# A change to a kernel

A Trainium2 kernel in raw Bass. Each change is traced through the code before it is run; then its result is given, and at the end why.

## The inputs

The reference program's inputs, by name, type and shape:

~~~text
x: float32 [64, 32, 256]
ctx_1024: float32 [64, 257, 256]
L0_xattn_Wq: float32 [256, 256]
L0_xattn_bq: float32 [256]
L0_xattn_Aq: float32 [8, 256]
L0_xattn_Bq: float32 [256, 8]
L0_xattn_Wk: float32 [256, 256]
L0_xattn_bk: float32 [256]
L0_xattn_Ak: float32 [8, 256]
L0_xattn_Bk: float32 [256, 8]
L0_xattn_Wv: float32 [256, 256]
L0_xattn_bv: float32 [256]
L0_xattn_Av: float32 [8, 256]
L0_xattn_Bv: float32 [256, 8]
L0_xattn_Wo: float32 [256, 256]
L0_xattn_bo: float32 [256]
L0_xattn_Ao: float32 [8, 256]
L0_xattn_Bo: float32 [256, 8]
L0_attn_ln1_g: float32 [256]
L0_attn_ln1_b: float32 [256]
L0_attn_ln2_g: float32 [256]
L0_attn_ln2_b: float32 [256]
L0_attn_tm_mu_k: float32 [256]
L0_attn_tm_mu_v: float32 [256]
L0_attn_tm_mu_r: float32 [256]
L0_attn_time_decay: float32 [256]
L0_attn_time_first: float32 [256]
L0_attn_Wk: float32 [256, 256]
L0_attn_Wv: float32 [256, 256]
L0_attn_Wr: float32 [256, 256]
L0_attn_Wo: float32 [256, 256]
L0_attn_router_w: float32 [256, 8]
L0_attn_cm_mu_k: float32 [8, 256]
L0_attn_cm_mu_r: float32 [8, 256]
L0_attn_eWk: float32 [8, 256, 512]
L0_attn_eWv: float32 [8, 512, 256]
L0_attn_eWr: float32 [8, 256, 256]
L0_ffn_w1s: float32 [256, 1024]
L0_ffn_w2s: float32 [256, 1024]
L0_ffn_w3s: float32 [1024, 256]
L0_ffn_W1: float32 [8, 256, 1024]
L0_ffn_W2: float32 [8, 256, 1024]
L0_ffn_W3: float32 [8, 1024, 256]
L0_ffn_Wg: float32 [256, 8]
~~~

## The kernel

This version passes the check below. Parts that the changes do not touch are left out, as marked.

~~~python
from contextlib import ExitStack
import concourse.bass as bass
from concourse import mybir
P = 128
F32 = mybir.dt.float32
BF16 = mybir.dt.bfloat16
I32 = mybir.dt.int32
U32 = mybir.dt.uint32
ALU = mybir.AluOpType
ACT = mybir.ActivationFunctionType
AX = mybir.AxisListType.X
EPS = 1e-5
# ... lines 13 to 16 left out
def need(eng, sem, value):
    if not isinstance(value, int) or value > 0:
        eng.wait_ge(sem, value)
EARLY = 2 + 2 + 2 * 256
LATE = 2 * 8 + 6 + 12 + 32 + 2 * 256
def perceiver_block(nc, x_in, ctx_n, ctx_t, w_att, lora, early_in, late_in, w_mix,
                    w_moe, w1s, w2s, w3s, W1, W2, W3, Wg, out):
    BATCH, S, D = x_in.shape
    KD = D // P
    G = BATCH * S // P
    BG = P // S
    TC = 2
    TL = TC * P + 1
    KW = TL + S
    R = lora.shape[0]
    E = Wg.shape[1]
# ... lines 33 to 36 left out
    TOK = BATCH * S
    SP1 = S + 1
# ... lines 39 to 42 left out
    with cx, nc.allow_non_contiguous_dma(reason="per-channel vectors, one element a partition"):
        def sb(name, shape, dt=F32, where=cx):
            return where.enter_context(nc.sbuf_tensor(name, shape, dt))
# ... lines 46 to 57 left out
        a_x2 = sb("a_x2", [P, G, D])
        xz = sb("xz", [P, G, D])
        iota_e = sb("iota_e", [P, E])
        tile_lo = sb("tile_lo", [P, G])
        NT1 = (2 * TOK - E) // P + E
        iota_t = sb("iota_t", [P, NT1])
        ws12 = a_x2[:].rearrange("p c d -> p (c d)").rearrange("p (i k h) -> p i k h", i=2, k=KD)
        r2_w = sb("r2_w", [P, KD, E])
        before_m = sb("before_m", [P, P], BF16)
        ones_m = sb("ones_m", [P, P], BF16)
        ones_e = sb("ones_e", [P, E])
        logits2, hot2 = sb("logits2", [P, G, E]), sb("hot2", [P, G, E])
        top2, at2 = sb("top2", [P, 2, 8]), sb("at2", [P, G, 8], U32)
        mask2 = sb("mask2", [P, G, E], BF16)
# ... lines 72 to 81 stand in the diff
        gate = sb("gate", [P, 2, G])
        t_w = sb("t_w", [P, 4, KD, D])
        ws3 = t_w[:].rearrange("p i k d -> p (i k d)").rearrange("p (f d) -> p f d", d=D)
        late = sb("late", [P, LATE])
        r_w = late[:, 0:16].rearrange("p (k e) -> p k e", e=E)
        mu = late[:, 16:22].rearrange("p (i k) -> p i k", k=KD)
        g1, b1, wd, u_c, g2_c, b2_c = (late[:, 22 + 2 * i:24 + 2 * i] for i in range(6))
        cm_mu = late[:, 34:34 + 2 * E * KD].rearrange("p (i e k) -> p i e k", i=2, k=KD)
        g2, b2 = (late[:, 66 + D * i:66 + D * (i + 1)] for i in range(2))
        wexp = sb("wexp", [P, KD])
        wneg = sb("wneg", [P, KD])
        e_room = sb("e_room", [P, KD])
        e_top = sb("e_top", [P, 1])
        r_low = sb("r_low", [P, 1])
        zero_rows = sb("zero_rows", [BATCH, D])
# ... lines 97 to 103 left out
        CAP_T = TOK // P
        T_ROWS = (E * CAP_T + E) * P
        logits = sb("logits", [P, G, E])
        top = sb("top", [P, G, 8])
        top_at = sb("top_at", [P, 2, 8], U32)
        hot = sb("hot", [P, G, 2, E])
        listed = sb("listed", [P, G, 2], U32)
# ... lines 111 to 113 left out
        earlier = sb("earlier", [P, 2, E], BF16)
        hot_rank = sb("hot_rank", [P, 2, E])
        rank = sb("rank", [P, 2])
        token = sb("token", [P, G, 2], I32)
        zero_tab = sb("zero_tab", [P, T_ROWS // P * 2], I32)
# ... lines 119 to 124 left out
        expert1, place1 = sb("expert1", [P, NT1], I32), sb("place1", [P, NT1], I32)
        pick = sb("pick", [P, NT1, 2], I32)
# ... lines 127 to 129 left out
        FLOATS_B = 10768
        arena_a = sb("arena_a", [P, FLOATS_A], F32, moe_scope)
        arena_b = sb("arena_b", [P, FLOATS_B], F32, moe_scope)
        class Carve:
            def __init__(self, arena, size, at=0):
                self.arena, self.size, self.at = arena, size, at
            def take(self, *shape):
                n = 1
                for d in shape:
                    n *= d
                lo, self.at = self.at, self.at + n
                assert self.at <= self.size, (self.at, self.size)
                flat = self.arena[:, lo:self.at]
                if len(shape) == 1:
                    return flat
                names = " ".join("abcd"[:len(shape)])
                return flat.rearrange(f"p ({names}) -> p {names}", **{"abcd"[i]: d for i, d in enumerate(shape)})
        N3 = 3
        in_a = Carve(arena_a, FLOATS_A)
        kT = [in_a.take(BG, KD, KW) for _ in range(N3)]
        ctx_sb = in_a.take(N3, BG * TC * D + D)
        KEY_F, VAL_F = BG * KD * KW, BG * TC * D + D
        assert in_a.at == N3 * (KEY_F + VAL_F) and N3 * KEY_F + VAL_F >= E * KD * FK
        early = in_a.take(EARLY)
        bq_c, bk_c = early[:, 0:KD], early[:, KD:2 * KD]
        bv_b, bo_b = early[:, 4:4 + D], early[:, 4 + D:4 + 2 * D]
        hn, v_own, o_nat = (in_a.take(2, D) for _ in range(3))
        hnT, qT, oT = (in_a.take(2, KD, P) for _ in range(3))
        prob = in_a.take(2, KW)
        probT = in_a.take(2, 3, P)
        w_T = in_a.take(4, KD, D)
        lora_sb = Carve(arena_b, FLOATS_B).take(8, D)[0:R]
        EI = 4
        in_b = Carve(arena_b, FLOATS_B)
        z_in = in_b.take(2, D)
        xn = [in_b.take(KD, BG, SP1) for _ in range(2)]
        pp, dk, e1b, e2b, e_in, evb, num, den, rw = (in_b.take(2, D) for _ in range(9))
        aa = in_b.take(2, D)
        z3, ei = in_b.take(2, D), in_b.take(EI, D)
        zT3 = in_b.take(2, KD, P)
        bb, er = in_b.take(D), in_b.take(2, D)
        rise, xm = in_b.take(KD, P), in_b.take(2, 3, KD, P)
        NM = 3
        in_a = Carve(arena_a, FLOATS_A)
        ewk_sb = in_a.take(E, KD * FK)
        ewv_sb = in_a.take(E, FKC * D)
        ewr_sb = xz[:].rearrange("p c d -> p (c d)").rearrange("p (e k) -> p e k", e=E)
        pair, y = in_a.take(NM, 2 * D), in_a.take(NM, D)
        wk_e = in_a.take(2, KD * FK)
        in_b = Carve(arena_b, FLOATS_B)
        prevT, diffT, xk, xr = (in_b.take(2, KD * P) for _ in range(4))
        assert in_b.at <= 4 * D + 2 * KD * BG * SP1 + 2 * D
        h_relu = sb("h_relu", [P, 2, FK], F32, moe_scope)
        hT = sb("hT", [P, 2, FK], F32, moe_scope)
        sig = sb("sig", [P, 2, D], F32, moe_scope)
        scratch = sb("scratch", [P, NT1 * E], F32, moe_scope)
        cmp_eg = scratch[:, 0:E * G].rearrange("p (e g) -> p e g", g=G)
        cmp_te = scratch[:].rearrange("p (t e) -> p t e", e=E)
        hot_moved = scratch[:, 0:2 * G * E].rearrange("p (g e) -> p g e", e=E)
        rows_e = nc.dram_tensor("rows_e", [BATCH * SP1, D], F32)
# ... lines 190 to 196 stand in the diff
            return (sem1(n) for n in names.split())
        ld_w, ld_e, ld_lora, ld_y = sems1("ld_w ld_e ld_lora ld_y")
        X_PARTS = ((0, 1), (1, 4), (4, 8), (8, 12), (12, 16))
        ld_x = [sem1(f"ld_x{i}") for i in range(len(X_PARTS))]
        ld_kt = [sem1(f"ld_kt{i}") for i in range(N3)]
        ld_ctx = [sem1(f"ld_ctx{i}") for i in range(N3)]
        po_id, dv_set, pe_lora, wneg_done, po_mix = sems1("po_id dv_set pe_lora wneg_done po_mix")
        pe_h, pe_q, pe_v, pe_s, pe_pt, pe_o, pe_ot, pe_w = sems1("pe_h pe_q pe_v pe_s pe_pt pe_o pe_ot pe_w")
        dv_st0, dv_xm, dv_v, dv_max, dv_o, dv_x1, dv_st1 = sems1("dv_st0 dv_xm dv_v dv_max dv_o dv_x1 dv_st1")
        ac_hn, ac_a, ac_h, ac_q, ac_exp, ac_pt, ac_ot = sems1("ac_hn ac_a ac_h ac_q ac_exp ac_pt ac_ot")
        po_r0, po_v1, po_r1, po_m1, po_r2, po_xb = sems1("po_r0 po_v1 po_r1 po_m1 po_r2 po_xb")
        ld_moe_r, ld_moe_k, ld_moe_v = sems1("ld_moe_r ld_moe_k ld_moe_v")
        ei_out = [sem1(f"ei_out{i}") for i in range(EI)]
        zero_out, zero_tab_out = sems1("zero_out zero_tab_out")
        pe_z, pe_k, pe_vv, pe_r, pe_x, pe_e, pe_l, pe_rank, pe_tot = sems1(
            "pe_z pe_k pe_vv pe_r pe_x pe_e pe_l pe_rank pe_tot")
        ac_zin, ac_xn, ac_eb, ac_e, ac_er, ac_z3, ac_zT, ac_lg = sems1(
            "ac_zin ac_xn ac_eb ac_e ac_er ac_z3 ac_zT ac_lg")
        dv_dk, dv_aa, dv_ev, dv_den2, dv_rw, dv_x2, dv_mv, dv_mask, dv_prod, dv_slot, dv_map = sems1(
            "dv_dk dv_aa dv_ev dv_den2 dv_rw dv_x2 dv_mv dv_mask dv_prod dv_slot dv_map")
        po_set, po_num, po_r3, po_ei, po_sum, po_tab = sems1(
            "po_set po_num po_r3 po_ei po_sum po_tab")
        m_pa, m_pr, m_ph, m_py, m_ap, m_asig, m_arelu, m_awk = sems1("m_pa m_pr m_ph m_py m_ap m_asig m_arelu m_awk")
        m_dd, m_dx, m_dsq, m_dy, m_mu, m_gap = sems1("m_dd m_dx m_dsq m_dy m_mu m_gap")
        m_got = [sem1(f"m_got{i}") for i in range(NM)]
        m_put = [sem1(f"m_put{i}") for i in range(NM)]
        m_x12, dv_map_a, dv_cnt_a, pe_tot_a, po_tab_a = sems1("m_x12 dv_map_a dv_cnt_a pe_tot_a po_tab_a")
        m_row, m_gate, m_token = sems1("m_row m_gate m_token")
# ... lines 225 to 232 left out
        TA = 9
        PICKED = ((0, 1), (1, 2), (2, 3), (3, 6), (6, TA), (TA, TA + 1), (TA + 1, TA + 2), (TA + 2, TA + 6), (TA + 6, TA + 15), (TA + 15, NT1))
        m_pick = [sem1(f"m_pick{i}") for i in range(len(PICKED))]
# ... lines 236 to 238 left out
        def of_seq(t):
            return t.rearrange("p (j s) -> p j s", s=S)
# ... lines 241 to 244 left out
        def picked_by(n):
            for i, (lo, hi) in enumerate(PICKED):
                if lo <= n < hi:
                    return m_pick[i], 16 * (hi - lo)
# ... lines 249 to 251 left out
        def moe_pick(sp, tiles):
            for n in tiles:
# ... lines 254 to 258 left out
                at = sp.value_load(place1[0:1, n:n + 1], min_val=0, max_val=T_ROWS // P - 1)
                sp.dma_start(pick[:, n], tab_e[bass.ds(at * P, P), :]).then_inc(picked_by(n)[0], 16)
        def moe_pool(pool):
            def gather(n):
# ... lines 263 to 265 left out
                        pool.wait_ge(ei_out[i], OUT_PER * len(range(i, G if n else CUT, EI)))
                if n == 0:
                    pool.wait_ge(zero_out, 16)
                    pool.wait_ge(dv_x1, G)
                e = pool.value_load(expert1[0:1, n:n + 1], min_val=0, max_val=E - 1)
                need(pool, m_dx, n - NM + 1)
                pool.wait_ge(*picked_by(n))
                nc.gpsimd.tensor_copy(mu_e[:, n % NM], cm_mu[:, :, e]).then_inc(m_mu, 1)
                rows = (CUT if n < TA else G) * BG * SP1 - 1
                for i in range(2):
                    nc.gpsimd.indirect_dma_start(out=pair[:, n % NM, i * D:(i + 1) * D], out_offset=None,
                                                 in_=rows_e.ap()[0:rows + 1, :],
                                                 in_offset=bass.IndirectOffsetOnAxis(ap=pick[:, n, i:i + 1], axis=0)
                                                 ).then_inc(m_got[n % NM], 16)
# ... lines 280 to 286 stand in the diff
                    gather(n)
                c = m - TA
                if 0 <= c < G:
                    if c == 0:
                        pool.wait_ge(dv_x2, G)
                        pool.wait_ge(ac_z3, G)
                    nc.gpsimd.tensor_tensor(x1[:, c], x1[:, c], a_x2[:, c], ALU.add).then_inc(m_x12, 1)
                if m == NT1 - NM:
                    second_constants()
            return gather, step
        def moe_tensor(pe):
            def turned(n):
                pe.wait_ge(m_got[n % NM], n // NM * 32 + 32)
                if n == 0:
# ... lines 301 to 317 left out
            def receptance(n):
                mapped(pe, n)
                e = pe.value_load(expert1[0:1, n:n + 1], min_val=0, max_val=E - 1)
# ... lines 321 to 329 left out
            def down(n):
                e = pe.value_load(expert1[0:1, n:n + 1], min_val=0, max_val=E - 1)
# ... lines 332 to 350 left out
        def moe_scalar(act):
            def copies(n):
# ... lines 353 to 361 left out
                e = act.value_load(expert1[0:1, n:n + 1], min_val=0, max_val=E - 1)
# ... lines 363 to 389 left out
        def moe_vector(dve):
            def row_numbers():
# ... lines 392 to 414 left out
                at = listed[:].rearrange("p g k -> p (g k)")
                nc.vector.tensor_tensor(lim_k[:], lim_k[:], at, ALU.is_gt)
# ... lines 417 to 456 left out
        def mix_sync(sp):
# ... lines 458 to 464 left out
            def store_normed(n):
                sp.wait_ge(po_ei, 2 * n + 2)
                for j in range(BG):
                    sp.dma_start(seqs_e[n * BG + j, 1:SP1], ei[j * S:(j + 1) * S, n % EI]).then_inc(ei_out[n % EI], 16)
            load_x(0)
            sp.dma_start(w_T.rearrange("p i k o -> p (i k o)"), w_att).then_inc(ld_w, 16)
            load_keys(0)
            load_x(1)
            load_keys(1)
            sp.dma_start(late[:], late_in).then_inc(ld_y, 16)
            sp.dma_start(t_w[:].rearrange("p i k o -> p (i k o)"), w_mix).then_inc(ld_y, 16)
            load_keys(2)
            load_x(2)
            for s in range(STEPS):
                n, g = s + N3, live(s - LAG - 4)
                if n in (5, 8):
                    load_x(3 if n == 5 else 4)
                if n < G:
                    load_keys(n)
                if s == 2:
# ... lines 485 to 492 stand in the diff
                    moe_pick(sp, range(TA))
            sp.dma_start(r2_w[:], Wg.rearrange("(k p) e -> p k e", p=P)).then_inc(ld_s, 16)
            moe_pick(sp, range(TA, NT1))
            sp.wait_ge(m_x12, G)
            for i, w in enumerate((w1s, w2s)):
                sp.dma_start(ws12[:, i], w.rearrange("(k p) h -> p k h", p=P)).then_inc(ld_s, 16)
            sp.dma_start(ws3, w3s.rearrange("(f p) d -> p f d", p=P)).then_inc(ld_s, 16)
        def mix_pool(pool):
            nc.gpsimd.memset(ident[:], 0.0)
            nc.gpsimd.memset(eps_pow[:], -0.5)
            pool.drain()
            nc.gpsimd.affine_select(out=ident[:], in_=ident[:], compare_op=ALU.not_equal, fill=1.0,
                                    base=0, pattern=[[-1, P]], channel_multiplier=1).then_inc(po_id, 1)
            pool.wait_ge(ld_e, 16)
            def time_mix_constants():
                pool.wait_ge(ld_y, 16 * 2)
                nc.gpsimd.memset(zero_rows[:], 0.0)
                nc.gpsimd.memset(zero_tab[:], 0)
# ... lines 511 to 520 left out
                nc.gpsimd.memset(w_tab[:].rearrange("p k (j s) -> p (k j) s", s=S)[:, :, S - 1:S], NEG).then_inc(po_mix, 1)
            def routing_constants():
# ... lines 523 to 527 left out
                nc.gpsimd.affine_select(out=before_m[:], in_=before_m[:], compare_op=ALU.is_gt, fill=0.0, base=0,
                                        pattern=[[1, P]], channel_multiplier=-1)
                nc.gpsimd.iota(iota_e[:], [[1, E]], base=0, channel_multiplier=0, allow_small_or_imprecise_dtypes=True)
                nc.gpsimd.iota(tile_lo[:], [[P, G]], base=0, channel_multiplier=0, allow_small_or_imprecise_dtypes=True)
                nc.gpsimd.iota(tile_hi[:], [[P, G]], base=P, channel_multiplier=0, allow_small_or_imprecise_dtypes=True)
                nc.gpsimd.memset(taken_a[:], 0.0)
                nc.gpsimd.iota(iota_t[:], [[1, NT1]], base=0, channel_multiplier=0, allow_small_or_imprecise_dtypes=True)
                for j in range(BG):
                    pool.drain()
                    nc.gpsimd.iota(token[j * S:(j + 1) * S], [[BG * SP1, G], [1, 2]], base=j * SP1, channel_multiplier=1)
# ... lines 538 to 541 left out
                nc.gpsimd.memset(dk.rearrange("p r (q s) -> p (r q) s", s=S)[:, :, 0:1], -NEG)
# ... lines 543 to 580 left out
                pool.wait_ge(dv_ev, n + 1)
                nc.gpsimd.tensor_tensor(num[:, n % 2], num[:, n % 2], aa[:, n % 2], ALU.add).then_inc(po_num, 1)
            def normed(n):
                pool.wait_ge(ac_z3, n + 1)
                need(pool, ei_out[n % EI], n // EI * OUT_PER)
                nc.gpsimd.tensor_tensor(ei[:, n % EI], z3[:, n % 2], g2, ALU.mult).then_inc(po_ei, 1)
                pool.wait_ge(po_ei, 2 * n + 1)
                nc.gpsimd.tensor_tensor(ei[:, n % EI], ei[:, n % EI], b2, ALU.add).then_inc(po_ei, 1)
            def count(n):
                pool.wait_ge(dv_mask, n + 1)
                need(pool, pe_rank, n)
                need(pool, po_sum, n)
                if n > CUT:
                    pool.wait_ge(pe_tot_a, 1)
# ... lines 595 to 601 stand in the diff
                                                 out_offset=bass.IndirectOffsetOnAxis(ap=listed[:, n, k:k + 1], axis=0),
                                                 in_=token[:, n], in_offset=None).then_inc(po_tab_a if n < CUT else po_tab, 16)
            gather, moe = moe_pool(pool)
            rstd0(0)
            for s in range(STEPS):
                a, c = live(s), live(s - 2)
                w, x, g, h, i = (live(s - LAG - k) for k in (2, 3, 4, 5, 6))
                if live(s + 1) is not None:
                    rstd0(s + 1)
                if w is not None:
                    numerator(w)
                if i is not None:
                    list_tokens(i)
                if g is not None:
# ... lines 616 to 637 left out
        def mix_tensor(pe):
# ... lines 639 to 701 left out
            def scores(n):
# ... lines 703 to 706 left out
                for k in range(KD):
                    for j in range(BG):
                        last = nc.tensor.matmul(bS[j * S:(j + 1) * S, 0:KW], qT[:, n % 2, k, j * S:(j + 1) * S],
                                                kT[n % N3][:, j, k], start=k == 0, stop=k == KD - 1)
                last.then_inc(pe_s, 1)
            def prob_T(n):
# ... lines 713 to 717 left out
                for j in range(BG):
                    last = nc.tensor.matmul(bPL[j * S:(j + 1) * S, TC * P + j * S:TC * P + (j + 1) * S],
                                            prob[:, n % 2, TL:KW], ident[:, j * S:(j + 1) * S], start=True, stop=True)
# ... lines 721 to 752 left out
            def attended(n):
# ... lines 754 to 759 left out
                for c in range(TC):
                    for j in range(BG):
                        last = nc.tensor.matmul(bXO[j * S:(j + 1) * S, 0:D], probT[:, n % 2, c, j * S:(j + 1) * S],
# ... lines 763 to 1005 left out
        def mix_vector(dve):
# ... lines 1007 to 1038 left out
            def change(n):
# ... lines 1040 to 1042 left out
                now, prev = (xn[n % 2][:, :, :, o:o + S].rearrange("p k j s -> p (k j) s") for o in (1, 0))
                nc.vector.tensor_tensor(of_seq(rise.rearrange("p k t -> p (k t)")), now, prev, ALU.subtract)
            def mixed(n):
                need(dve, pe_r, n - 1)
                for i in range(3):
                    for k in range(KD):
                        last = nc.vector.scalar_tensor_tensor(of_seq(xm[:, n % 2, i, k]), of_seq(rise[:, k]), mu[:, i, k:k + 1],
                                                              xn[n % 2][:, k, :, 0:S], ALU.mult, ALU.add)
# ... lines 1051 to 1055 left out
            def key_rise(n):
                need(dve, ac_e, n - 1)
                nc.vector.tensor_tensor(of_seq(dk[:, n % 2])[:, :, 1:S], of_seq(bK[:, 0:D])[:, :, 1:S],
                                        of_seq(pp[:, n % 2])[:, :, 0:S - 1], ALU.subtract).then_inc(dv_dk, 1)
# ... lines 1060 to 1097 left out
            def one_hot(n):
                nc.vector.tensor_tensor(hot[:, n], iota_e[:].unsqueeze(1).to_broadcast([P, 2, E]),
                                        top_at[:, n % 2, 0:2].unsqueeze(2).to_broadcast([P, 2, E]), ALU.is_equal)
# ... lines 1101 to 1259 left out
        GROUPS = [(0, 1), (1, 2)] + [(c, c + 2) for c in range(2, G, 2)]
        NGR = len(GROUPS)
        NT2 = (TOK - E) // P + E
        SLOTS = ([("s", c) for c in range(NGR + 2)] + [("r", n) for n in range(NT2)]
                 + [("s", c) for c in range(NGR + 2, G)])
        NSLOT = len(SLOTS)
        assert NSLOT == G + NT2
        UNIT_R = [SLOTS.index(("r", n)) for n in range(NT2)]
        UNIT_S = [SLOTS.index(("s", c)) for c in range(G)]
        HH = HC // 2
        NF, NZ = 2, NM
        rows_z = nc.dram_tensor("rows_z", [TOK, D], F32).ap()
        rows_f = nc.dram_tensor("rows_f", [NT2 * P, D], F32).ap()
        in_a = Carve(arena_a, FLOATS_A)
        we12 = in_a.take(NF, 2 * KD * H).rearrange("p w (i k h) -> p w i k h", i=2, k=KD)
        we3 = in_a.take(NF, HC, D)
        ya, yb = (in_a.take(G, D) for _ in range(2))
        in_b = Carve(arena_b, FLOATS_B)
        zT_c = in_b.take(G, KD, P)
        hT_f = in_b.take(2, HC, P)
# ... lines 1280 to 1295 stand in the diff
                count[i % parts] += 16 * n
                yield sems[i % parts], count[i % parts]
        after_moe = [NT1 // NM * 32] * NM
        got_all = list(counted_on(m_got, NM, after_moe, [2 * (hi - lo) for lo, hi in GROUPS] + [1] * NT2))
# ... lines 1300 to 1306 stand in the diff
        def in_slot(i, kind):
            return SLOTS[i][1] if 0 <= i < NSLOT and SLOTS[i][0] == kind else None
        def part2_sync(sp):
            for c in range(G):
                sp.wait_ge(c_dv_z, c + 1)
                sp.dma_start(rows_z[c * P:(c + 1) * P, :], z4[:, c]).then_inc(c_put, 16)
            def load_w12(n):
                e = sp.value_load(expert2[0:1, n:n + 1], min_val=0, max_val=E - 1)
                if n >= NF:
                    sp.wait_ge(g_pe_g, UNIT_R[n - NF] * 2 + 2)
                for i, w in enumerate((W1, W2)):
                    sp.dma_start(we12[:, n % NF, i], w[e].rearrange("(k p) h -> p k h", p=P)).then_inc(got_w12[n][0], 16)
            def load_w3(n):
                e = sp.value_load(expert2[0:1, n:n + 1], min_val=0, max_val=E - 1)
# ... lines 1321 to 1337 stand in the diff
            for c in range(G - 1):
                sp.wait_ge(f_sum, c + 1)
                sp.dma_start(out_nat[c], xz[:, c]).then_inc(f_out, 16)
            sp.wait_ge(g_dv_y, NSLOT)
            sp.dma_start(out_nat[G - 1], xz[:, G - 1]).then_inc(f_out, 16)
            sp.wait_ge(f_out, 16 * G)
        def part2_pool(pool):
            for i in range(NM):
                pool.wait_ge(m_put[i], NT1 // NM * 16)
            pool.wait_ge(m_row, 1)
            def gather_sums(g, i=None, half=None):
                for c in range(*GROUPS[g]):
                    if half not in (None, c % 2):
                        continue
                    if half is not None:
                        pool.wait_ge(g_pe_u, i * 2 + 1 + half)
                    for k, t in enumerate((ya, yb)):
                        nc.gpsimd.indirect_dma_start(out=t[:, c], out_offset=None, in_=rows_y[:, :],
                                                     in_offset=bass.IndirectOffsetOnAxis(ap=slot1[:, k, c:c + 1], axis=0)
                                                     ).then_inc(got_sum[g][0], 16)
            def rstd(g):
                lo, hi = GROUPS[g]
# ... lines 1360 to 1377 stand in the diff
            gather_sums(0)
            gather_sums(1)
            rstd(0)
            for i in range(NGR):
                if i + 2 < NGR:
                    gather_sums(i + 2, i, 0)
                if i + 1 < NGR:
# ... lines 1385 to 1394 stand in the diff
                pool.wait_ge(*put_tile[n])
            for (lo, hi), (landed, _) in zip(Y_PARTS, got_y):
                for c in range(lo, hi):
                    if c % 2 == 0:
                        half = UNIT_R[NT2 - 1] * 2 + 4 + c // 2
                        pool.wait_ge(*((g_pe_g, half + 1) if half < 2 * NSLOT - 2 else (g_pe_u, half)))
                    nc.gpsimd.indirect_dma_start(out=yg[:, c], out_offset=None, in_=rows_f[:, :],
                                                 in_offset=bass.IndirectOffsetOnAxis(ap=slot2[:, c:c + 1], axis=0)
                                                 ).then_inc(landed, 16)
        def part2_tensor(pe):
            def transposed(g):
                lo, hi = GROUPS[g]
                pe.wait_ge(c_dv_z, hi)
                need(pe, c_ac_z, g)
                for c in range(lo, hi):
                    for k in range(KD):
                        last = nc.tensor.transpose(bZ[:, ((c - lo) * KD + k) * P:((c - lo) * KD + k + 1) * P],
                                                   z4[:, c, k * P:(k + 1) * P], ident[:])
                last.then_inc(c_pe_z, 1)
            def router(g):
                lo, hi = GROUPS[g]
                pe.wait_ge(c_ac_z, g + 1)
                need(pe, c_dv_prod, g)
                for c in range(lo, hi):
                    for k in range(KD):
                        last = nc.tensor.matmul(bL[:, (c - lo) * E:(c - lo + 1) * E], zT_c[:, c, k], r2_w[:, k],
                                                start=k == 0, stop=k == KD - 1)
                last.then_inc(c_pe_l, 1)
            def ranks(g):
                lo, hi = GROUPS[g]
                pe.wait_ge(c_dv_mask, g + 1)
                for c in range(lo, hi):
                    o = bL[:, (2 + c - lo) * E:(3 + c - lo) * E]
                    nc.tensor.matmul(o, before_m[:], mask2[:, c], start=True, stop=False)
                    if c > lo:
                        nc.tensor.matmul(o, ones_m[:], mask2[:, lo], start=False, stop=False)
                    last = nc.tensor.matmul(o, ones_m[:], earlier2[:, g], start=False, stop=True)
# ... lines 1432 to 1437 stand in the diff
                for k in range(KD):
                    last = nc.tensor.transpose(bZ[:, k * P:(k + 1) * P], zr[:, n % NZ, k * P:(k + 1) * P], ident[:])
                last.then_inc(c_pe_z, 1)
            def hidden(u, half):
                n = in_slot(u, "r")
                if n is None:
                    zT, w12 = zT_c[:, in_slot(u, "s")], ws12
                else:
                    zT, w12 = zT_f[:, n % NF], we12[:, n % NF]
                    if half == 0:
                        pe.wait_ge(c_ac_z, NGR + n + 1)
                        pe.wait_ge(*got_w12[n])
                for i, (bank, done, free) in enumerate(((bU, g_pe_u, g_ac_g), (bG, g_pe_g, g_dv_h))):
                    need(pe, free, u * 2 + half - 1)
# ... lines 1452 to 1457 left out
                    last.then_inc(done, 1)
            def down(u):
                n = in_slot(u, "r")
                if n is not None:
                    pe.wait_ge(*got_w3[n])
                w3 = ws3 if n is None else we3[:, n % NF]
                pe.wait_ge(g_dv_h, u * 2 + 2)
                need(pe, g_dv_y, u - 1)
                for f in range(HC):
                    last = nc.tensor.matmul(bY[u % 2][:, 0:D], hT_f[:, u % 2, f], w3[:, f], start=f == 0, stop=f == HC - 1)
                last.then_inc(g_pe_y, 1)
            transposed(0)
            pe.wait_ge(ld_s, 16 * 4)
# ... lines 1471 to 1476 stand in the diff
                if i + 1 < NGR:
                    transposed(i + 1)
                if in_slot(i + 1, "r") is not None:
                    transpose_z(in_slot(i + 1, "r"))
                if i > 0:
                    down(i - 1)
                if i + 1 < NGR:
                    router(i + 1)
            down(NSLOT - 1)
        def part2_scalar(act):
            nc.scalar.preload_act_table(ACT.Gelu)
            def copy_z(g):
                lo, hi = GROUPS[g]
                act.wait_ge(c_pe_z, g + 1)
                nc.scalar.activation(zT_c[:, lo:hi].rearrange("p c k t -> p (c k t)"), bZ[:, 0:(hi - lo) * KD * P],
                                     ACT.Copy).then_inc(c_ac_z, 1)
            def router(g):
                lo, hi = GROUPS[g]
                act.wait_ge(c_pe_l, g + 1)
                nc.scalar.activation(logits2[:, lo:hi].rearrange("p c e -> p (c e)"), bL[:, 0:(hi - lo) * E],
                                     ACT.Copy).then_inc(c_ac_lg, 1)
            def copy_tile(n):
                act.wait_ge(c_pe_z, NGR + n + 1)
                if n >= NF:
                    act.wait_ge(g_pe_g, UNIT_R[n - NF] * 2 + 2)
                nc.scalar.activation(zT_f[:, n % NF].rearrange("p k t -> p (k t)"), bZ[:, 0:KD * P],
                                     ACT.Copy).then_inc(c_ac_z, 1)
# ... lines 1504 to 1514 left out
            for i in range(NSLOT):
# ... lines 1516 to 1518 left out
                if i + 1 < NGR:
# ... lines 1520 to 1522 left out
                if i + 1 < NGR:
                    router(i + 1)
        def part2_vector(dve):
            dve.wait_ge(m_x12, G)
            dve.wait_ge(m_gate, 1)
            def combine(g):
                chunks = range(*GROUPS[g])
                lo, hi = GROUPS[g]
# ... lines 1531 to 1543 left out
                nc.vector.tensor_scalar(var4[:, lo:hi], mv4[:, lo:hi, 1], EPS, None, ALU.add).then_inc(c_dv_var, 1)
            def normed(g):
                dve.wait_ge(c_po_r, g + 1)
                for c in range(*GROUPS[g]):
                    nc.vector.tensor_scalar(z4[:, c], xz[:, c], mv4[:, c, 0:1], rs4[:, c:c + 1],
                                            ALU.subtract, ALU.mult).then_inc(c_dv_z, 1)
            def largest(g):
                lo, hi = GROUPS[g]
# ... lines 1552 to 1558 left out
                nc.vector.tensor_tensor(hot2[:, lo:hi], iota_e[:].unsqueeze(1).to_broadcast([P, hi - lo, E]),
                                        at2[:, lo:hi, 0:1].to_broadcast([P, hi - lo, E]), ALU.is_equal)
                dve.drain()
                if g == 0:
                    dve.wait_ge(m_token, 1)
                nc.vector.tensor_copy(mask2[:, lo:hi], hot2[:, lo:hi])
                nc.vector.tensor_tensor(earlier2[:, g + 1], earlier2[:, g], hot2[:, lo], ALU.add)
                dve.drain()
                last = nc.vector.tensor_tensor(earlier2[:, g + 1], earlier2[:, g + 1],
                                               hot2[:, hi - 1] if hi - lo > 1 else no_hot[:], ALU.add)
                last.then_inc(c_dv_mask, 1)
            def places(g):
                lo, hi = GROUPS[g]
                dve.wait_ge(c_pe_rank, g + 1)
                last = nc.vector.tensor_tensor(hot_r2[:, 0:hi - lo], hot2[:, lo:hi],
                                               bL[:, 2 * E:(2 + hi - lo) * E].rearrange("p (c e) -> p c e", e=E), ALU.mult)
                last.then_inc(c_dv_prod, 1)
                dve.drain()
# ... lines 1577 to 1583 stand in the diff
                dve.drain()
                nc.vector.reduce_sum(n_tiles[:], cmp_eg, AX)
                dve.drain()
                nc.vector.tensor_tensor_scan(t_end[:], ones_e[:], n_tiles[:], 0.0, ALU.mult, ALU.add)
                dve.drain()
                nc.vector.tensor_tensor(cmp_te[:, 0:NT2], t_end[:].unsqueeze(1).to_broadcast([P, NT2, E]),
                                        iota_t[:, 0:NT2].unsqueeze(2).to_broadcast([P, NT2, E]), ALU.is_le)
                nc.vector.tensor_tensor(moved[:], t_end[:], n_tiles[:], ALU.subtract)
                dve.drain()
                nc.vector.reduce_sum(te_f[:, 0:NT2], cmp_te[:, 0:NT2], AX)
                dve.drain()
                nc.vector.tensor_scalar(expert2[:], te_f[:, 0:NT2], float(E - 1), None, ALU.min)
                nc.vector.tensor_tensor(cmp_te[:, 0:NT2], cmp_te[:, 0:NT2],
                                        n_tiles[:].unsqueeze(1).to_broadcast([P, NT2, E]), ALU.mult)
                nc.vector.scalar_tensor_tensor(te_f[:, 0:NT2], te_f[:, 0:NT2], float(CAP_T), iota_t[:, 0:NT2],
                                               ALU.mult, ALU.add)
                dve.drain()
                nc.vector.reduce_sum(tb_f[:, 0:NT2], cmp_te[:, 0:NT2], AX)
                dve.drain()
                nc.vector.tensor_tensor(place2[:], te_f[:, 0:NT2], tb_f[:, 0:NT2], ALU.subtract).then_inc(c_dv_map, 1)
            def row_numbers():
# ... lines 1605 to 1611 left out
                nc.vector.scalar_tensor_tensor(slot2[:], moved_k[:, 0:G], float(P), listed2[:],
                                               ALU.mult, ALU.add).then_inc(c_dv_row, 1)
            def products(u, half):
                dve.wait_ge(g_ac_g, u * 2 + half + 1)
                dve.wait_ge(g_pe_g, u * 2 + half + 1)
                if half == 0:
                    need(dve, g_pe_y, u - 1)
                nc.vector.tensor_tensor(hT_f[:, u % 2, half * HH:(half + 1) * HH].rearrange("p f t -> p (f t)"),
                                        bG[half][:], act_g[:, half], ALU.mult).then_inc(g_dv_h, 1)
            def take(u):
                c, n = in_slot(u, "s"), in_slot(u, "r")
                dve.wait_ge(g_pe_y, u + 1)
                if n is not None:
                    if n >= NF:
                        dve.wait_ge(*put_tile[n - NF])
                    nc.vector.tensor_copy(yr[:, n % NF], bY[u % 2][:, 0:D]).then_inc(g_dv_y, 1)
                else:
                    nc.vector.tensor_tensor(xz[:, c], bY[u % 2][:, 0:D], xz[:, c], ALU.add).then_inc(g_dv_y, 1)
            def finish(part):
                dve.drain()
                dve.wait_ge(*got_y[part])
                for c in range(*Y_PARTS[part]):
                    nc.vector.tensor_tensor(xz[:, c], xz[:, c], yg[:, c], ALU.add).then_inc(f_sum, 1)
            combine(0)
            normed(0)
            for i in range(NSLOT):
                if i >= 2:
                    take(i - 2)
                if i + 1 < NGR:
                    combine(i + 1)
                if i < NGR:
                    largest(i)
                products(i, 0)
                if i == NSLOT - 1:
                    finish(1)
                if i < NGR:
                    places(i)
                if i + 1 < NGR:
# ... lines 1650 to 1655 stand in the diff
                if i == NSLOT - 2:
                    finish(0)
            take(NSLOT - 2)
            finish(2)
            dve.drain()
            take(NSLOT - 1)
        with nc.Block() as block:
            @block.sync
            def _(sp):
                mix_sync(sp)
                part2_sync(sp)
            @block.gpsimd
            def _(pool):
                mix_pool(pool)
# ... lines 1670 to 1682 left out
def laid_out(inputs):
# ... lines 1684 to 1690 left out
    G = x.shape[0] * x.shape[1] // P
# ... lines 1692 to 1700 left out
    main, last = by_chunk[:, :, :T], by_chunk[:, :, T]
    main = main.reshape(G, BG, P, T // P, D)
    nat = main.transpose(0, 2, 1, 3, 4).reshape(G, P, -1)
    last_rows = np.repeat(last, P // BG, axis=1)
    order = main.transpose(0, 1, 3, 2, 4).reshape(G, BG, T, D)
    order = np.concatenate([order, last[:, :, None]], axis=2)
    ctx_t = order.reshape(G, BG, T + 1, D // P, P).transpose(0, 4, 1, 3, 2)
    arrays = {
        "x": x,
        "ctx_n": np.concatenate([nat, last_rows], axis=2),
        "ctx_t": ctx_t.reshape(G, P, -1),
        "w_att": np.stack([in_k(att["W" + n].T) for n in "qkvo"], axis=1).reshape(P, -1),
        "lora": np.concatenate([att["A" + n] for n in "qkvo"] + [att["B" + n].T for n in "qkvo"], axis=1),
        "early": np.concatenate([col(att["bq"]), col(att["bk"]), row(att["bv"]), row(att["bo"])], axis=1),
        "late": np.concatenate([in_k(tm["router_w"]).reshape(P, -1)] + [col(tm["tm_mu_" + n]) for n in "kvr"]
                               + [col(tm[n]) for n in ("ln1_g", "ln1_b", "time_decay", "time_first", "ln2_g", "ln2_b")]
                               + [tm["cm_mu_" + n].reshape(-1, P).T for n in "kr"]
                               + [row(tm["ln2_g"]), row(tm["ln2_b"])], axis=1),
        "w_mix": np.stack([in_k(tm["W" + n]) for n in "kvro"], axis=1).reshape(P, -1),
# ... lines 1720 to 1724 left out
    arrays["w_moe"] = np.concatenate(packed, axis=1)
# ... lines 1726 to 1728 left out
def kernel(**inputs):
# ... lines 1730 to 1734 left out
    for name, a in laid_out(inputs).items():
        arrays[f"in_{name}_dram"] = a
        args.append(nc.dram_tensor(f"in_{name}_dram", a.shape, _mybir.dt.from_np(a.dtype), kind="ExternalInput").ap())
    shape = inputs['x'].shape
    args.append(nc.dram_tensor("out_0_dram", shape, _mybir.dt.float32, kind="ExternalOutput").ap())
# ... lines 1740 to 1742 left out
~~~

## The check

Each version is built for the chip and then run in the instruction-level simulator with its race detector on. The run must end, and the outputs must be finite and agree with the reference within bounds. A version can fail by a data race, a semaphore race, a deadlock, NaN or inf, wrong values, a read of memory that it has not written, or a refusal by the build. The simulator fills memory that was never written with NaN and refuses most reads of bytes that still belong to an earlier tile. The race detector takes semaphore waits and drains, with what follows from them, as order. Queue order serves between TensorE's matmuls and transposes, except in the row-tile case below; on another engine it does not order a compute instruction's write after an earlier compute instruction's read, whatever the distance. It also counts as data races, when nothing orders them, two engines on one PSUM bank and 32-partition quadrant, reads included; two matmuls from different row tiles of one tiling mode into one bank and quadrant; and two Pool instructions in which different Q7 cores both read or both write the same 16 partitions, the cores being counted from each operand's start partition. A wait on an engine's compute instruction covers its earlier compute instructions. Most reads of SBUF or PSUM bytes last written under another tensor's name are refused, padding included.

## Change 1, to the kernel above

~~~diff
--- before.py
+++ after.py
@@ -72,10 +72,13 @@
         earlier2 = sb("earlier2", [P, G // 2 + 2, E], BF16)
         no_hot, hot_r2, rank2 = sb("no_hot", [P, E]), sb("hot_r2", [P, 2, E]), sb("rank2", [P, 2])
         listed2, slot2 = sb("listed2", [P, G], U32), sb("slot2", [P, G], U32)
-        token2 = sb("token2", [P, G], I32)
+        NL = E * (BATCH * S // P) + E
+        iota_l, token2 = sb("iota_l", [P, NL]), sb("token2", [P, G])
+        list_i, q_i, r_i = sb("list_i", [P, NL], U32), sb("q_i", [P, 2], U32), sb("r_i", [P, 2], U32)
+        q_f, r_f = sb("q_f", [P, 2]), sb("r_f", [P, 2])
         NT2_ = (BATCH * S - E) // P + E
         expert2, place2 = sb("expert2", [P, NT2_], I32), sb("place2", [P, NT2_], I32)
-        pick2 = sb("pick2", [P, NT2_, 1], I32)
+        pick2 = sb("pick2", [P, NT2_, 1], U32)
         st4, mv4 = sb("st4", [P, 2, 6]), sb("mv4", [P, G, 2])
         var4, rs4 = sb("var4", [P, G]), sb("rs4", [P, G])
         slot1 = sb("slot1", [P, 2, G], U32)
@@ -190,7 +193,6 @@
         seqs_e = rows_e.ap().rearrange("(b s) d -> b s d", s=SP1)
         rows_y = nc.dram_tensor("rows_y", [NT1 * P, D], F32).ap()
         tab_e = nc.dram_tensor("tab_e", [T_ROWS, 2], I32).ap()
-        tab_f = nc.dram_tensor("tab_f", [T_ROWS, 1], I32).ap()
         def sem1(name):
             return sem(name)
         def sems1(names):
@@ -280,7 +282,9 @@
             def second_constants():
                 nc.gpsimd.memset(earlier2[:, 0], 0.0)
                 nc.gpsimd.memset(no_hot[:], 0.0)
-                nc.gpsimd.iota(token2[:], [[P, G]], base=0, channel_multiplier=1).then_inc(m_token, 1)
+                nc.gpsimd.iota(iota_l[:], [[1, NL]], base=0, channel_multiplier=0, allow_small_or_imprecise_dtypes=True)
+                nc.gpsimd.iota(token2[:], [[P, G]], base=0, channel_multiplier=1,
+                               allow_small_or_imprecise_dtypes=True).then_inc(m_token, 1)
             def step(m):
                 n = m + NM
                 if n < NT1:
@@ -485,8 +489,6 @@
                     sp.wait_ge(po_mix, 1)
                     sp.dma_start(seqs_e[:, 0], zero_rows[:]).then_inc(zero_out, 16)
                     sp.dma_start(tab_e.rearrange("(p f) o -> p (f o)", p=P), zero_tab[:]).then_inc(zero_tab_out, 16)
-                    sp.dma_start(tab_f.rearrange("(p f) o -> p (f o)", p=P),
-                                 zero_tab[:, 0:T_ROWS // P]).then_inc(zero_tab_out, 16)
                 if g is not None:
                     store_normed(g)
                 if s == MOE_AT - 2:
@@ -595,7 +597,7 @@
                 nc.gpsimd.tensor_tensor(earlier[:, (n + 1) % 2], earlier[:, n % 2], mask[:, n % 2], ALU.add).then_inc(po_sum, 1)
             def list_tokens(n):
                 if n == 0:
-                    pool.wait_ge(zero_tab_out, 32)
+                    pool.wait_ge(zero_tab_out, 16)
                 pool.wait_ge(dv_slot, n + 1)
                 for k in range(2):
                     nc.gpsimd.indirect_dma_start(out=tab_e[:, :],
@@ -1280,16 +1282,16 @@
         act_g = in_b.take(2, HH * P)
         zr, z4, yg = in_b.take(NZ, D), ya, x1
         zT_f, yr = in_b.take(NF, KD, P), in_b.take(NF, D)
+        at_row, at_list = in_b.take(2, P), in_b.take(2, NL)
         bZ, bU, bG, bY, bL = banks[0], banks[1:3], banks[3:5], banks[5:7], banks[7]
         g_pe_u, g_pe_g, g_pe_y, g_ac_g, g_dv_h, g_dv_y = sems1("g_pe_u g_pe_g g_pe_y g_ac_g g_dv_h g_dv_y")
         c_put = sem1("c_put")
         c_pe_z, c_pe_l, c_pe_rank, c_ac_z, c_ac_lg = sems1("c_pe_z c_pe_l c_pe_rank c_ac_z c_ac_lg")
-        c_dv_var, c_dv_z, c_dv_mask, c_dv_prod, c_dv_slot, c_dv_map, c_dv_row = sems1(
-            "c_dv_var c_dv_z c_dv_mask c_dv_prod c_dv_slot c_dv_map c_dv_row")
-        c_po_r, c_po_tab = sems1("c_po_r c_po_tab")
+        c_dv_var, c_dv_z, c_dv_mask, c_dv_prod, c_dv_at, c_dv_map, c_dv_row = sems1(
+            "c_dv_var c_dv_z c_dv_mask c_dv_prod c_dv_at c_dv_map c_dv_row")
+        c_po_r, c_po_pick, c_pe_list, c_dv_list = sems1("c_po_r c_po_pick c_pe_list c_dv_list")
         f_sum, f_out = sems1("f_sum f_out")
         Y_PARTS = ((0, 8), (8, 12), (12, G))
-        AHEAD = 3
         def counted_on(sems, parts, first, sizes):
             count = list(first)
             for i, n in enumerate(sizes):
@@ -1300,7 +1302,6 @@
         got_sum, got_tile = got_all[:NGR], got_all[NGR:]
         after_tiles = [max(v for s, v in got_all if s is m) for m in m_got]
         got_y = list(counted_on(m_got, NM, after_tiles, [hi - lo for lo, hi in Y_PARTS]))
-        got_pick = list(counted_on(m_pick, 2 * AHEAD, [16 * (hi - lo) for lo, hi in PICKED[:2 * AHEAD]], [1] * NT2))
         got_w12 = list(counted_on(ld_kt, NF, [len(range(i, G, N3)) * 16 for i in range(NF)], [2] * NT2))
         got_w3 = list(counted_on(ld_ctx, NF, [len(range(i, G, N3)) * 16 for i in range(NF)], [1] * NT2))
         put_tile = list(counted_on(m_put, NF, [NT1 // NM * 16] * NF, [1] * NT2))
@@ -1321,17 +1322,9 @@
                 if n >= NF:
                     sp.wait_ge(g_pe_y, UNIT_R[n - NF] + 1)
                 sp.dma_start(we3[:, n % NF], W3[e].rearrange("(f p) d -> p f d", p=P)).then_inc(got_w3[n][0], 16)
-            def pick_rows(n):
-                at = sp.value_load(place2[0:1, n:n + 1], min_val=0, max_val=T_ROWS // P - 1)
-                sp.dma_start(pick2[:, n], tab_f[bass.ds(at * P, P), :]).then_inc(got_pick[n][0], 16)
             sp.wait_ge(c_dv_map, 1)
-            sp.wait_ge(c_po_tab, 16 * G)
-            for n in range(AHEAD):
-                pick_rows(n)
             for n in range(NT2):
                 load_w12(n)
-                if n + AHEAD < NT2:
-                    pick_rows(n + AHEAD)
                 if n > 0:
                     load_w3(n - 1)
             load_w3(NT2 - 1)
@@ -1360,18 +1353,11 @@
                 pool.wait_ge(c_dv_var, g + 1)
                 nc.gpsimd.tensor_tensor(rs4[:, lo:hi], var4[:, lo:hi], eps_pow[:].to_broadcast([P, hi - lo]),
                                         ALU.pow).then_inc(c_po_r, 1)
-            def list_rows(g):
-                pool.wait_ge(*((g_pe_y, g) if g else (g_pe_g, 2)))
-                if g == 0:
-                    pool.wait_ge(zero_tab_out, 32)
-                    pool.wait_ge(m_token, 1)
-                pool.wait_ge(c_dv_slot, g + 1)
-                for c in range(*GROUPS[g]):
-                    nc.gpsimd.indirect_dma_start(out=tab_f[:, :],
-                                                 out_offset=bass.IndirectOffsetOnAxis(ap=listed2[:, c:c + 1], axis=0),
-                                                 in_=token2[:, c:c + 1], in_offset=None).then_inc(c_po_tab, 16)
             def gather_tile(n):
+                at = pool.value_load(place2[0:1, n:n + 1], min_val=0, max_val=NL - 1)
                 need(pool, c_pe_z, NGR + n - NZ + 1 if n >= NZ else 0)
+                nc.gpsimd.tensor_copy(pick2[:, n], list_i[:, bass.ds(at, 1)]).then_inc(c_po_pick, 1)
+                pool.wait_ge(c_po_pick, n + 1)
                 nc.gpsimd.indirect_dma_start(out=zr[:, n % NZ], out_offset=None, in_=rows_z[:, :],
                                              in_offset=bass.IndirectOffsetOnAxis(ap=pick2[:, n, 0:1], axis=0)
                                              ).then_inc(got_tile[n][0], 16)
@@ -1385,10 +1371,9 @@
                     rstd(i + 1)
                 if i + 2 < NGR:
                     gather_sums(i + 2, i, 1)
-                list_rows(i)
             pool.wait_ge(c_put, G * 16)
+            pool.wait_ge(c_dv_list, 1)
             for n in range(NT2):
-                pool.wait_ge(*got_pick[n])
                 gather_tile(n)
             pool.wait_ge(c_dv_row, 1)
             for n in range(NT2 - NF, NT2):
@@ -1432,6 +1417,13 @@
                 if g == NGR - 1:
                     last = nc.tensor.matmul(bL[:, 4 * E:5 * E], ones_m[:], earlier2[:, NGR], start=True, stop=True)
                 last.then_inc(c_pe_rank, 1)
+            def listed_rows(g):
+                lo, hi = GROUPS[g]
+                pe.wait_ge(c_dv_at, g + 1)
+                for c in range(lo, hi):
+                    last = nc.tensor.matmul(bL[:, 8 * E:8 * E + NL], at_row[:, c % 2], at_list[:, c % 2],
+                                            start=c == 0, stop=c == G - 1)
+                last.then_inc(c_pe_list, 1)
             def transpose_z(n):
                 pe.wait_ge(c_ac_z, NGR + n)
                 pe.wait_ge(*got_tile[n])
@@ -1471,6 +1463,8 @@
             router(0)
             for i in range(NSLOT):
                 hidden(i, 0)
+                if 0 < i <= NGR:
+                    listed_rows(i - 1)
                 if i < NGR:
                     ranks(i)
                 hidden(i, 1)
@@ -1577,7 +1571,26 @@
                 nc.vector.reduce_sum(rank2[:, 0:hi - lo], hot_r2[:, 0:hi - lo], AX)
                 dve.drain()
                 nc.vector.scalar_tensor_tensor(listed2[:, lo:hi], at2[:, lo:hi, 0], float(TOK), rank2[:, 0:hi - lo],
-                                               ALU.mult, ALU.add).then_inc(c_dv_slot, 1)
+                                               ALU.mult, ALU.add)
+            def list_factors(g):
+                lo, hi = GROUPS[g]
+                n = hi - lo
+                dve.drain()
+                nc.vector.tensor_scalar(q_i[:, 0:n], listed2[:, lo:hi], 7, None, ALU.logical_shift_right)
+                nc.vector.tensor_scalar(r_i[:, 0:n], listed2[:, lo:hi], P - 1, None, ALU.bitwise_and)
+                dve.drain()
+                nc.vector.tensor_copy(q_f[:, 0:n], q_i[:, 0:n])
+                nc.vector.tensor_copy(r_f[:, 0:n], r_i[:, 0:n])
+                dve.drain()
+                need(dve, c_pe_list, g)
+                for c in range(lo, hi):
+                    nc.vector.tensor_scalar(at_row[:, c % 2], iota_l[:, 0:P], r_f[:, c - lo:c - lo + 1], None, ALU.is_equal)
+                    last = nc.vector.tensor_scalar(at_list[:, c % 2], iota_l[:], q_f[:, c - lo:c - lo + 1],
+                                                   token2[:, c:c + 1], ALU.is_equal, ALU.mult)
+                last.then_inc(c_dv_at, 1)
+            def take_list():
+                dve.wait_ge(c_pe_list, NGR)
+                nc.vector.tensor_copy(list_i[:], bL[:, 8 * E:8 * E + NL]).then_inc(c_dv_list, 1)
             def tile_map():
                 nc.vector.tensor_tensor(cmp_eg, bL[:, 4 * E:5 * E].unsqueeze(2).to_broadcast([P, E, G]),
                                         tile_lo[:].unsqueeze(1).to_broadcast([P, E, G]), ALU.is_gt)
@@ -1650,6 +1663,10 @@
                     normed(i + 1)
                 if i == NGR - 1:
                     tile_map()
+                if i < NGR:
+                    list_factors(i)
+                if i == NGR:
+                    take_list()
                 products(i, 1)
                 if i == NGR:
                     row_numbers()
~~~

### Trace

**Step 1. The diff in order.**
- SBUF: `iota_l`, `list_i` [P, NL], small `q_i`, `r_i`, `q_f`, `r_f`; `token2` becomes F32 and `pick2` U32.
- DRAM `tab_f` goes, with its zeroing DMA; the `zero_tab_out` wait drops from 32 to 16.
- `second_constants` writes `iota_l` and the F32 `token2`, then increments `m_token`.
- Arena B gains `at_row` and `at_list`. `c_dv_slot` and `c_po_tab` go; `c_dv_at`, `c_po_pick`, `c_pe_list`, `c_dv_list` come. `AHEAD`, `got_pick`, `pick_rows` and `list_rows` go.
- `gather_tile` copies a `list_i` column into `pick2`.
- PE gains `listed_rows`, which accumulates in `bL[:, 8E:8E+NL]`, after `hidden(i, 0)` in slots 1 to NGR.
- DVE gains `list_factors` (end of `places` work, before `products(i, 1)`) and `take_list` in slot NGR.

**Step 2. Shapes and space.** drop `a_x2` viewed as (2, 2, h), beside `late` ending in 2*256, gives D = 256. The five `X_PARTS` end at 16, so G = 16 and H = 1024, HC = 8. NL = 8*16 + 8 = 136. `bL` columns 64 to 200 are used, of 512, so one bank holds them. Arena B: 4096 (`zT_c`) + 2048 + 1024 + 768 + 512 + 512 = 8960, plus 256 + 272 = 9488, under 10768. The new SBUF names add little over 1 KiB per partition; the total cannot be formed from the printed lines.

**Step 3. Removed tables and counts.** `zero_tab_out` now gets one DMA, 16, and `list_tokens` waits for 16. The old second user, `list_rows`, is gone. `m_token` is still waited for in `largest(0)`, before the first `list_factors`, and the wait on the last iota covers the earlier `iota_l`. `m_pick` is no longer used after the first part. No waiter is left without its increment.

**Step 4. Could the new waits lock up?** First trip: DVE slot 0 runs `list_factors(0)` with no `c_pe_list` need and raises `c_dv_at` to 1; PE slot 1 runs `listed_rows(0)`, waiting for 1. DVE `list_factors(1)` needs `c_pe_list` >= 1, which PE reaches after `hidden(1, 0)`, which needs products of slot 0, issued earlier on DVE. A middle trip g = 5 repeats this with 5 and 6. GROUPS gives NGR = 2 + 7 = 9; the last `listed_rows(8)` is in slot 9, and `take_list` in DVE slot 9 waits for 9. Pool then waits for `c_dv_list` 1. The chain moves forward.

**Step 5. Operands.** `q_i` is the shift by 7 and `r_i` the low 7 bits, both U32 in and out; each is copied to fp32 before use as a pointer scalar. The drains stand between each write and read. `pick2[:, n]` and `list_i` are SBUF, which Pool may read; `take_list` moves PSUM data out by DVE. `gather_tile` loads `place2` after `c_dv_list`, and `take_list` comes after `tile_map` on DVE, so that value has landed. `c_po_pick` orders the copy before the indirect DMA. `at_row` slots c % 2 are rewritten only after `c_pe_list` >= g. These hold.

**Step 6. Does the accumulation survive its bank?** The group is `start=c == 0, stop=c == G - 1`, open from slot 1 to slot 9. Between `listed_rows(0)` and `listed_rows(1)` PE issues, into the same `bL`, `ranks(1)` with `start=True` and `router(2)` with `start=k == 0`. The Trainium skill's PSUM page states that a first matmul clears the written bits of the whole 2 KiB bank over the quadrants written; here all four. So columns 64 to 200 lose their bits. `listed_rows(1)`, c = 2 onward with `start=False`, then overwrites rather than adds. In the middle the same recurs: `listed_rows(5)` wipes what group 4 left. At the end PE slot 8 runs `ranks(8)`, then slot 9 runs `listed_rows(8)`: chunk 14 overwrites, chunk 15 adds. `list_i` keeps only tokens of chunks 14 and 15; the rest read 0. `gather_tile` would fetch row 0 for most rows and the routed results would be wrong. On a chip this is finite but wrong.

(GROUPS check: (0,1), (1,2), then (2,4) to (14,16). Group 1 is chunk 1 alone, so in the trip above `listed_rows(1)` handles c = 1, not c = 2; the overwrite is the same.)

**Step 7. Does another engine touch `bL` while `listed_rows` writes?** Readers of `bL`: ScalarE `router(g)`, copying `bL[:, 0:...]` to `logits2` after `c_pe_l` g+1; DVE `places`, `tile_map`, `take_list`. DVE first: `places(i-1)` reads `bL` and drains before `list_factors(i-1)` raises `c_dv_at`, and `tile_map` in slot 8 also precedes `list_factors(8)`, so `listed_rows` follows those reads.

ScalarE, with i = 1. PE slot 0 ends with `router(1)`, raising `c_pe_l` to 2. ScalarE may then begin `router(1)`'s copy out of `bL`, the last work of its slot 0. PE goes on to `hidden(1, 0)`, then `listed_rows(0)`, waiting `c_dv_at` >= 1, then writes `bL`. What must PE have seen of that copy?
- `hidden(1, 0)` needs `g_ac_g` >= 1 and `g_dv_h` >= 1: the first gelu half of slot 0. `router(1)` on ScalarE stands last in that slot, after the gelu work of slot 0, so this wait does not reach it.
- `c_dv_at` 1 comes from `list_factors(0)` in DVE slot 0. The DVE waits for `c_ac_lg` of group 1 can only belong to `largest(1)`, in slot 1, later than `list_factors(0)`.
- DVE `normed(1)` waits for Pool's `c_po_r`, which rests on `c_dv_var`; no ScalarE logits copy there.

Formerly the next PE write to `bL` was `ranks(1)`, which waits `c_dv_mask` >= 2, after `largest(1)` had the logits. The new matmul is placed ahead of that wait. Lines 1504 to 1518 and 1552 to 1558 are left out, yet `router(i + 1)` is printed as the last thing in the ScalarE slot, and PE's printed wait values stop at gelu 2i-1.

A middle trip, i = 5: `listed_rows(4)` waits `c_dv_at` 5, and ScalarE's copy for group 5 is ordered only by `c_ac_lg` 6 through `largest(5)`. Again unordered. For i = 9 no router remains, so that trip is clean. Columns differ (0 to 16 against 64 to 200), but bank 7 and all quadrants are the same, and the check counts this as a race.

**Step 8. Remaining places.** `take_list` reads `bL` after `c_pe_list` 9; PE writes `bL` no further after `listed_rows(8)`, since `ranks` stops at slot 8. That closes.

**Step 9. Weighing.** Two faults are forecast. The wrong list from cleared bits would show in the output on a chip. The PE write against the ScalarE logits read on bank 7 lacks any ordering semaphore from slot 1 on, so the race detector should meet it during the run, before outputs are compared. A data race is the forecast, the cleared bits being the second candidate.

Verdict before the run: it fails with a data race (chance of passing: 3 in 100).

### Result

The version failed with a data race.

~~~text
PsumBankConflict: PSUM bank conflict (core 0): PE WRITE(bank7) and the earlier Activation READ(bank7) both use PSUM bank 7, partitions 0-31, and nothing orders them: the earlier instruction is Activation instruction #649 and engine PE is only synchronized with Activation instructions through #648.
Prior Instruction I-13300 : ACT Activation wait:S[c_pe_l]>=2 out=[dt.float32@logits2_set+8:[[128, 128], [1, 8]]] in=[dt.float32@bank7_set:[[512, 128], [1, 8]], 0, 1, 0] func=ActivationFunctionType.Copy  update:S[c_ac_lg]++1
Current Instruction I-9138 :  PE Matmult wait:S[c_dv_at]>=1 out=[dt.float32@bank7_set+64:[[512, 128], [1, 136]]] in=[dt.float32@arena_b_set+9216:[[10768, 128], [1, 136]], dt.float32@arena_b_set+8960:[[10768, 128], [1, 128]]] start_tensor_calc=True stop_tensor_calc=False tile_size=(128, 128) tile_position=(0, 0)  update:S[c_pe_list]++1
~~~

## Trying a fix

Step 7 found it: the PE write at `+64`, waiting `c_dv_at>=1`, is `listed_rows(0)`; Activation #649 is `router(1)`'s copy, while PE knows only #648. Step 6's cleared bits remain behind it. Running the whole group after the last `ranks` must cure both.

~~~diff
--- before.py
+++ after.py
@@ -1464,6 +1464,7 @@
             for i in range(NSLOT):
                 hidden(i, 0)
-                if 0 < i <= NGR:
-                    listed_rows(i - 1)
+                if i == NGR:
+                    for g in range(NGR):
+                        listed_rows(g)
                 if i < NGR:
                     ranks(i)
@@ -1664,7 +1665,7 @@
                 if i == NGR - 1:
                     tile_map()
-                if i < NGR:
-                    list_factors(i)
                 if i == NGR:
+                    for g in range(NGR):
+                        list_factors(g)
                     take_list()
                 products(i, 1)
~~~

In slot 9 no `router` or `ranks` writes `bL`, so no `start=True` splits the group. `c_dv_at` now follows `largest(8)`, which likely waits for the last logits copy, and `tile_map`. The two loops alternate through `c_dv_at` and `c_pe_list` over two buffers, after `products(9, 0)`; the first tile is needed only in slot 10, so no cycle appears. Counts and space stay unchanged. The remaining risk is a fault in `gather_tile`, which the failing run never reached. Chance of passing: 85 in 100.

The patched version passed the check.

The run confirms the race is gone and outputs agree; the patched version was not run on a chip. The patch cures the fault and keeps the split group whole. It gives up building the list slot by slot, with `list_factors` in slots 0 to 8 and `listed_rows` in slots 1 to 9: both loops now stand in slot 9. Moving `listed_rows` behind `ranks(i)` would likely order the logits copy, but leave the cleared bits. That `largest(8)` waits for the copy rests on left-out lines.

## Why change 1 failed

The rule is the stated check's: two engines on one PSUM bank and quadrant need an order, whatever the columns. In the passing kernel the next PE write into `bL` stood behind `c_dv_mask`, which `largest` raises, likely after the logits copy. A chip can be harmed: by the Trainium skill's PSUM page, overlapping accesses raise `PSUM_COLLISION` and can spoil the read. Whether the two would overlap on a chip was not tried.

The trace in hindsight. Step 7 decided it. Its remark that PE's printed waits stop at gelu 2i-1 is incomplete: PE's `router(1)` also waits for `c_ac_z` >= 2, which still says nothing of the logits copy. Its reading of `largest(1)` rests on left-out lines; the result agrees with it. Step 6's cleared bits never showed in a run, yet the reading is sound: `ranks` and `router` issue `start=True` matmuls between the groups.

To carry over. When matmuls are inserted into a PSUM bank ahead of an existing wait, find the semaphore that shows PE each other engine's last read of that bank and quadrant, even at other columns, and check that no `start` matmul falls inside an accumulation left open there.
